# A change to a kernel

A Trainium2 kernel in raw Bass. Each change is traced through the code before it is run; then its result is given, and at the end why.

## The inputs

From the reference program:

~~~python
kernel_name = 'mk_decoder_postln_d1_seqx_r8_95b9ea'
~~~

The reference program's inputs, by name, type and shape:

~~~text
x: float32 [16, 56, 256]
ctx_2048: float32 [16, 1500, 256]
mask_BxS2_ik0: int32 [16, 1500]
L0_attn_Wq: float32 [256, 256]
L0_attn_bq: float32 [256]
L0_attn_Wk: float32 [256, 128]
L0_attn_bk: float32 [128]
L0_attn_Wv: float32 [256, 128]
L0_attn_bv: float32 [128]
L0_attn_Wo: float32 [256, 256]
L0_attn_bo: float32 [256]
L0_attn_Wr: float32 [256, 16]
L0_attn_br: float32 [16]
L0_xattn_Wq: float32 [256, 256]
L0_xattn_bq: float32 [256]
L0_xattn_Wk: float32 [256, 256]
L0_xattn_bk: float32 [256]
L0_xattn_Wv: float32 [256, 256]
L0_xattn_bv: float32 [256]
L0_xattn_Wo: float32 [256, 256]
L0_xattn_bo: float32 [256]
L0_xattn_ln_gamma: float32 [256]
L0_xattn_ln_beta: float32 [256]
L0_xattn_residual_scale: float32 []
L0_ffn_weight_up: float32 [1024, 256]
L0_ffn_weight_down: float32 [256, 1024]
L0_ffn_norm_weight: float32 [256]
L0_ffn_gamma: float32 [256]
~~~

## The kernel

This version passes the check below. Parts that the changes do not touch are left out, as marked.

~~~python
from contextlib import ExitStack
import numpy as np
import concourse.bass as bass
from concourse import mybir
F32 = mybir.dt.float32
F32R = mybir.dt.float32r
BF16 = mybir.dt.bfloat16
I32 = mybir.dt.int32
ALU = mybir.AluOpType
ACT = mybir.ActivationFunctionType
AX = mybir.AxisListType
B, SEQ, D = 16, 56, 256
CTX = 1500
NH, HD = 16, 16
NKV = 8
HID = 1024
TOPK = SEQ // 2
TILES = B // 2
G3 = 4
GROUPS = TILES // G3
SLOT = 64
KD = D // 128
CT = 125
NT = CTX // CT
NCH = 3
CH = CTX // NCH
TPC = NT // NCH
QUAD = 4 * SEQ
# ... lines 29 to 34 left out
MAGIC = 1.5 * 2.0 ** 23
QB = 127.0
R_BQK, R_BO1, R_BO2, R_LNG, R_LNB, R_NW, R_FG = 0, 384, 640, 896, 1152, 1408, 1664
R_ALL = 1920
C_BV1, C_BQ2, C_BK2, C_BV2, C_BR, C_RS = 0, 2, 6, 8, 10, 11
# ... lines 40 to 45 stand in the diff
    shape = list(ap.shape)
    shape[axis] = n
    return ap.to_broadcast(shape)
def build(nc, x, xT, ctxT, mask, w_qk, w_v, w_r, w_o, w_q2, w_k2, w_v2, w_o2, w_up, w_down,
          rows, cols, consts, out):
    with ExitStack() as ctx:
        def sb(name, shape, dt=F32):
            return ctx.enter_context(nc.sbuf_tensor(name, shape, dt))
        def sem(name):
            return ctx.enter_context(nc.semaphore(name))
        SC = ctx.enter_context(nc.psum_tensor("SC", [128, 2, 2, 512], F32))
        ACC = ctx.enter_context(nc.psum_tensor("ACC", [128, 2, 512], F32))
        W0 = ctx.enter_context(nc.psum_tensor("W0", [128, 512], F32))
        W1 = ctx.enter_context(nc.psum_tensor("W1", [128, 512], F32))
        W = [W0, W1]
        Wb = [w[:, :].bitcast(BF16) for w in W]
        kc = sb("kc", [128, K_ALL])
# ... lines 63 to 67 left out
        rc = sb("rc", [128, R_ALL])
        cc = sb("cc", [128, C_ALL])
        ident_b = sb("ident_b", [128, 128], BF16)
# ... lines 71 to 77 stand in the diff
            for o, n in ((0, 384), (384, 128), (512, 32), (544, D), (800, 512)))
        wo2 = sb("wo2", [128, KD, D])
        wk_hi = sb("wk_hi", [128, KD, D], F32R)
        wk_lo = sb("wk_lo", [128, KD, D], F32R)
        wv_hi = sb("wv_hi", [128, KD, D], F32R)
        wv_lo = sb("wv_lo", [128, KD, D], F32R)
        wup = sb("wup", [128, KD, HID], BF16)
        wdn = sb("wdn", [128, HID // 128, D], F32R)
        wsum = sb("wsum", [128, 2])
        wscale = sb("wscale", [128, 2])
# ... lines 88 to 90 left out
        rs = sb("rs", [128, 1])
        mscale = sb("mscale", [CT, B * NT])
        mbias = sb("mbias", [CT, B * NT])
        x1_all = sb("x1_all", [128, TILES, D])
        q2_all = sb("q2_all", [128, TILES, 4, 128])
        oT_all = q2_all[:, :, 0:KD, :].rearrange("p t j n -> p j t n")
# ... lines 97 to 109 left out
        pT = sb("pT", [128, NKV, 128])
        vbd = sb("vbd", [128, 2, NKV, 32])
        raw = [v2[i][:, :, :].rearrange("p a n -> p (a n)") for i in range(2)]
        at = [0]
        def cut(n):
            i, o = at[0] // (NT * D), at[0] % (NT * D)
            if o + n > NT * D:
                i, o = i + 1, 0
            at[0] = i * NT * D + o + n
            return raw[i][:, o:o + n]
        early_at = [0]
        def cut_early(n):
            early_at[0] += n
            assert early_at[0] <= 8 * CTX
            return early[:, early_at[0] - n:early_at[0]]
# ... lines 125 to 151 left out
        T1[0].kbd, T1[0].pT, T1[0].vbd = kbd, pT, vbd
        T1[1].kbd = cut_early(2 * NKV * SEQ).rearrange("p (b n) -> p b n", b=2)
        T1[1].pT = cut_early(NKV * 128).rearrange("p (g n) -> p g n", g=NKV)
        T1[1].vbd = cut_early(2 * NKV * 32).rearrange("p (b g n) -> p b g n", b=2, g=NKV)
        er = cut(64)
        sg = [cut(SEQ + 4) for _ in range(3)]
        m8 = cut(8)
        negm = sb("negm", [128, SEQ], BF16)
        drop = cut_early(NH * SEQ // 2).bitcast(BF16).rearrange("p (h k) -> p h k", h=NH)
# ... lines 161 to 175 stand in the diff
        wk_raw, wv_raw = (raw[0][:, 2 * HID + 512 * i:2 * HID + 512 * i + 512] for i in range(2))
        mski = kbd[0:CT, 0, 0:B * NT].bitcast(I32)
        accm, denm = kbd[:, 0, :], kbd[:, 1, :]
        acc_own, den_own, rec_own = (
            pT[:, :, :].rearrange("p g n -> p (g n)")[:, 128 * i:128 * i + 2 * SEQ] for i in range(3))
# ... lines 181 to 248 left out
        v_ready = sem("v_ready")
# ... lines 250 to 260 left out
        den_read = sem("den_read")
        den_folded = sem("den_folded")
        rec_ready = sem("rec_ready")
        o2_ready = sem("o2_ready")
# ... lines 265 to 271 stand in the diff
        xqT_ready = sem("xqT_ready")
        xqT_copied = sem("xqT_copied")
        up_ready = sem("up_ready")
        z_ready = sem("z_ready")
# ... lines 276 to 279 left out
        dn_ready = sem("dn_ready")
        dn_read = sem("dn_read")
# ... lines 282 to 284 left out
        def _(sp):
            sp.dma_start(kc[:, :], consts).then_inc(const_in, 16)
            sp.dma_start(cc[:, :], cols).then_inc(const_in, 16)
            sp.dma_start(rc[:, :], rows.partition_broadcast(128)).then_inc(const_in, 16)
# ... lines 289 to 293 left out
            sp.dma_start(wo2[:, :, :], w_o2.rearrange("(k p) n -> p k n", p=128)).then_inc(wself_in, 16)
# ... lines 295 to 341 left out
        def _(te):
# ... lines 343 to 347 left out
            def stage1(r, u, phase):
# ... lines 349 to 394 left out
                elif phase == 4:
                    te.wait_ge(pTa_copied, t + 1)
                    te.wait_ge(pTb_copied, t + 1)
                    for g in range(NKV):
                        for b in range(2):
                            c = 128 * (g // 4) + SLOT * b
                            mm = te.matmul(m.W[0][32 * (g % 4):32 * (g % 4) + 32, c:c + SLOT], m.vbd[:, b, g, :],
                                           m.pT[:, g, SLOT * b:SLOT * b + SLOT], start=True, stop=True)
                    mm.then_inc(oT_ready, 1)
                elif phase == 5:
                    te.wait_ge(oT_copied, t * 2 + 2)
                    for k in range(KD):
                        mm = te.matmul(m.W[1][:, 0:D], m.oT[:, k, :], wo[:, k, :], start=k == 0, stop=k == KD - 1)
                    mm.then_inc(o1_ready, 1)
                elif phase == 6:
                    te.wait_ge(x1_ready, t * 2 + 2)
                    for j in range(KD):
                        mm = te.transpose(m.W[0][:, 128 * j:128 * j + 128], m.y1[:, 128 * j:128 * j + 128], ident)
                    mm.then_inc(x1T_ready, 1)
                elif phase == 7:
                    te.wait_ge(x1T_copied, t + 1)
                    for q in range(4):
                        for k in range(KD):
                            mm = te.matmul(m.W[1][:, 128 * q:128 * q + 128], wq2[:, k, 128 * q:128 * q + 128],
                                           m.x1T[:, k, :], start=k == 0, stop=k == KD - 1)
                    mm.then_inc(q2_ready, 1)
# ... lines 421 to 424 left out
            def pair(r, more):
# ... lines 426 to 435 left out
                stage1(0, u, 0)
            with te.Fori(0, TILES // 2 - 1) as r:
                pair(r, True)
# ... lines 439 to 445 stand in the diff
                    te.wait_ge(chi_ready, m * NCH + (c + 1))
                    te.wait_ge(clo_ready, m * NCH + (c + 1))
                if r < 2:
                    if not first:
                        te.wait_ge(v_ready, m * NT + (TPC * c + r - 1))
                    n = 0
                    for wi, ci in three:
                        w = (wk_hi, wk_lo)[wi]
                        for kk in range(KD):
                            mm = te.matmul(W[r][:, 0:CH], w[:, kk, 128 * r:128 * r + 128],
                                           cparts[ci][:, c, kk, :], start=n == 0, stop=n == 5)
                            n += 1
                    mm.then_inc(w_ready[r], 1)
                else:
                    for bank in range(2):
                        i = 2 * (r - 2) + bank
                        if r == 2:
                            te.wait_ge(k_ready, m * (2 * NCH) + (2 * c + bank + 1))
                        else:
# ... lines 465 to 470 stand in the diff
                            for kk in range(KD):
                                mm = te.matmul(W[bank][0:CT, 0:D], cparts[ci][:, c, kk, CT * i:CT * i + CT],
                                               w[:, kk, :], start=n == 0, stop=n == 5)
                                n += 1
                        mm.then_inc(w_ready[bank], 1)
            def scores(n, par, i, prev):
# ... lines 477 to 482 left out
                for q in range(4):
                    for part in range(2):
                        mm = te.matmul(SC[0:CT, i % 2, q // 2, QUAD * (q % 2):QUAD * (q % 2) + QUAD],
                                       kst[par][:, q, CT * i:CT * i + CT], qbd[par][part][:, q, :, :],
                                       start=part == 0, stop=part == 1)
                mm.then_inc(s2_ready, 1)
            def weigh(n, par, i, prev=False):
                te.wait_ge(p2_clip, n * NT + (i + 1))
                te.wait_ge(v_ready, n * NT + (i + 1))
                if i == 0 and prev:
                    te.wait_ge(acc_read, n)
                for q in range(4):
                    mm = te.matmul(ACC[64 * (q % 2):64 * (q % 2) + 64, q // 2, 0:QUAD],
                                   v2[par][0:CT, i, 64 * q:64 * q + 64],
                                   p2[i % 3][:, QUAD * q:QUAD * q + QUAD],
                                   start=i == 0, stop=i == NT - 1)
                mm.then_inc(pv_done, 1)
            def denominators(n, project):
                te.wait_ge(p2_added, n * (NT - 1) + (NT - 1))
                if project:
                    te.wait_ge(v_ready, n * NT + (2 * NT + 1))
                for q in range(4):
# ... lines 505 to 540 stand in the diff
                    te.wait_ge(h_ready, g * G3 + (i - 1))
                for j in range(2):
                    for k in range(KD):
                        mm = te.matmul(SC[:, i % 2, j, :], xqT[:, i, k, :], wup[:, k, 512 * j:512 * j + 512],
                                       start=k == 0, stop=k == KD - 1)
                mm.then_inc(up_ready, 1)
            def turn(g, i):
                te.wait_ge(h_ready, g * G3 + (i + 1))
                for hh in range(2):
                    if i >= 1:
                        te.wait_ge(hTlo_ready, g * (2 * G3) + (2 * i + hh - 1))
                    for k in range(4):
                        mm = te.transpose(ACC[:, hh, 128 * k:128 * k + 128],
                                          th[i][:, 512 * hh + 128 * k:512 * hh + 128 * k + 128], ident)
                    mm.then_inc(hT_ready, 1)
            def down(g, i):
                if i >= 2:
                    te.wait_ge(dn_read, g * G3 + (i - 1))
                for part, ready in ((0, hThi_ready), (1, hTlo_ready)):
                    for hh in range(2):
                        te.wait_ge(ready, g * (2 * G3) + (2 * i + hh + 1))
                        for k in range(4 * hh, 4 * hh + 4):
                            mm = te.matmul(W[i % 2][:, 0:D], hT[i % 2][part][:, k, :],
# ... lines 564 to 576 stand in the diff
                        for k in range(KD):
                            o = 128 * (KD * (i % 2) + k)
                            mm = te.transpose(Wb[pair][:, o:o + 128], xq[:, i, 128 * k:128 * k + 128], ident_b[:, :])
                    mm.then_inc(xqT_ready, 1)
# ... lines 581 to 588 left out
        def _(se):
            def stage1(r, u, phase):
                t, m = r * 2 + u, T1[u]
                if phase == 0:
                    se.wait_ge(rv_ready, t + 1)
# ... lines 594 to 596 left out
                elif phase == 1:
                    se.wait_ge(qT_ready, t + 1)
                    se.copy(m.qT.rearrange("p j n -> p (j n)"), m.W[0][:, 0:256]).then_inc(qT_copied, 1)
                elif phase == 2:
                    se.wait_ge(s1_sub, t * 2 + 2)
                    se.activation(m.pe3, m.pe3, ACT.Exp, scale=SCALE).then_inc(p1_exp, 1)
# ... lines 603 to 605 left out
                elif phase == 4:
                    se.wait_ge(oT_ready, t + 1)
                    for j in range(2):
                        se.activation(m.oT[:, j, :], m.W[0][:, 128 * j:128 * j + 128], ACT.Identity,
                                      bias=cc[:, C_BV1 + j:C_BV1 + j + 1]).then_inc(oT_copied, 1)
# ... lines 611 to 613 left out
                elif phase == 6:
                    se.wait_ge(q2_ready, t + 1)
                    for q in range(4):
                        se.activation(q2_all[:, bass.ds(t, 1), q, :].rearrange("p o n -> p (o n)"),
                                      m.W[1][:, 128 * q:128 * q + 128], ACT.Identity,
                                      bias=cc[:, C_BQ2 + q:C_BQ2 + q + 1]).then_inc(q2_copied, 1)
            se.wait_ge(set_cols, 2)
            def pair(r, more):
# ... lines 622 to 635 left out
            def evacuate(m, par, k, item0, item1):
                c, r = k // TPC, k % TPC
                if r < 2:
                    bank, item = ((0, item0 + (3 * c + 1)), (1, item1 + (3 * c + 1)))[r]
                    se.wait_ge(w_ready[bank], item)
                    for h in range(2):
                        se.activation(kst[par][64 * h:64 * h + 64, 2 * r + h, CH * c:CH * c + CH],
                                      W[bank][64 * h:64 * h + 64, 0:CH], ACT.Identity,
                                      bias=cc[64 * h:64 * h + 64, C_BK2 + r:C_BK2 + r + 1])\
                          .then_inc(khi_ready, 1)
                else:
                    for bank, item in ((0, item0), (1, item1)):
# ... lines 648 to 654 stand in the diff
                    se.wait_ge(p2_added, n * (NT - 1) + max(i - 3, 1))
                elif prev:
                    se.wait_ge(pv_done, n * NT + (i - 2))
                    se.wait_ge(p2_added, n * (NT - 1) + (i - 2))
                col = n * NT + i
                se.activation(p2[i % 3].rearrange("p (a n) -> p a n", a=2),
                              SC[0:CT, i % 2, :, 0:HQ], ACT.Exp,
                              bias=mbias[:, bass.ds(col, 1)], scale=mscale[:, bass.ds(col, 1)])\
# ... lines 663 to 671 stand in the diff
            for k in range(NT):
# ... lines 673 to 690 stand in the diff
                            Wb[pair][:, 0:512]).then_inc(xqT_copied, 1)
                for i in range(G3 + 1):
# ... lines 693 to 699 stand in the diff
                        for hh in range(2):
                            se.wait_ge(hT_ready, g * (2 * G3) + (2 * (i - 1) + hh + 1))
                            se.copy(hT[(i - 1) % 2][0][:, 4 * hh:4 * hh + 4, :].rearrange("p k n -> p (k n)"),
                                    ACC[:, hh, :]).then_inc(hThi_ready, 1)
        @block.gpsimd
        def _(ge):
            ge.memset(ones[:, :], 1.0).then_inc(set_ones, 1)
            ge.memset(ones_b[:, :], 1.0).then_inc(set_ones, 1)
            ge.memset(half[:, :], -0.5).then_inc(set_ones, 1)
            ge.wait_ge(set_ones, 3)
            def dropped(r):
                ge.wait_ge(negm_ready, r + 1)
                ge.tensor_tensor(drop, spread(negm[:, :], 1, NH), spread(dh, 2, SEQ), ALU.mult)\
                  .then_inc(drop_ready, 1)
            def root(r):
                for u in range(2):
                    ge.wait_ge(y1_veps, r * 2 + (u + 1))
                    ge.tensor_tensor(T1[u].rstd, T1[u].veps, half[:, 0:1], ALU.pow).then_inc(y1_rstd, 1)
            dropped(0)
            with ge.Fori(0, TILES // 2 - 1) as r:
                root(r)
                dropped(r + 1)
            root(TILES // 2 - 1)
            def split_low(m, par, c):
# ... lines 724 to 731 stand in the diff
                        split_low(n + 2, par, 0)
                    if i == 8 and prep1:
                        split_low(n + 2, par, 1)
                    if i >= 1:
                        ge.wait_ge(p2_clip, n * NT + (i + 1))
                        if i == 1:
                            ge.wait_ge(den_ready, n + 1)
                        if i >= 2:
                            ge.wait_ge(p2_added, n * (NT - 1) + (i - 1))
                        first = p2[0] if i == 1 else psum2
                        ge.tensor_tensor(psum2, first, p2[i % 3], ALU.add)\
                          .then_inc(p2_added, 1)
            for c in range(NCH):
# ... lines 745 to 759 stand in the diff
            ve.tensor_copy(ident_b[:, :], ident)
            ve.memset(mark[:, :], 0.0)
            ve.tensor_scalar(nbr[:, :], cc[:, C_BR:C_BR + 1], -1.0, None, ALU.mult).then_inc(set_cols, 1)
            ve.tensor_scalar(rs[:, :], cc[:, C_RS:C_RS + 1], 0.0, 0.3, ALU.max, ALU.min).then_inc(set_cols, 1)
            ve.tensor_scalar(mbias[:, :], mski, 0.5, None, ALU.is_gt).then_inc(set_mask, 1)
            ve.wait_ge(set_mask, 1)
            ve.tensor_scalar(mscale[:, :], mbias[:, :], SCALE, None, ALU.mult)
            ve.tensor_scalar(mbias[:, :], mbias[:, :], CLIP, -CLIP, ALU.mult, ALU.add).then_inc(set_mask, 1)
            for hi, lo, r, arrived in ((wk_hi, wk_lo, wk_raw, wk_in), (wv_hi, wv_lo, wv_raw, wv_in)):
# ... lines 769 to 771 left out
                ve.wait_ge(wkv_split, 1 if r is None else (1 if hi is wk_hi else 3))
                ve.tensor_tensor(lo[:, :, :], r, hi[:, :, :].bitcast(F32), ALU.subtract).then_inc(wkv_split, 1)
# ... lines 774 to 778 left out
            ve.tensor_scalar(wscale[:, :], W0[:, 0:2], 1.0 / (D * HID), 1e-8, ALU.mult, ALU.max)\
              .then_inc(wq_mean, 1)
            ve.wait_ge(wq_mean, 1)
            ve.reciprocal(winv[:, :], wscale[:, :]).then_inc(wq_inv, 1)
            ve.tensor_scalar(sgam[:, :], rc[:, R_FG:R_FG + D], wscale[:, 1:2], None, ALU.mult)
            ve.wait_ge(wq_inv, 1)
            for i, (r, o) in enumerate(((up_raw, wup), (down_raw, wdn))):
                ve.tensor_scalar(r, r, winv[:, i:i + 1], MAGIC, ALU.mult, ALU.add).then_inc(wq_scaled, 1)
                ve.wait_ge(wq_scaled, i + 1)
                ve.tensor_scalar(r, r, -MAGIC, 1.0, ALU.add, ALU.min).then_inc(wq_round, 1)
# ... lines 789 to 797 stand in the diff
                    ve.wait_ge(qk_ready, t + 1)
                    ve.tensor_tensor(m.qk, m.P[0][:, 0:384], rc[:, R_BQK:R_BQK + 384], ALU.add).then_inc(qk_biased, 1)
                    ve.wait_ge(qk_biased, t + 1)
# ... lines 801 to 803 left out
                    ve.tensor_tensor(c3, q3, spread(cos, 1, 24), ALU.mult).then_inc(rope_cos, 1)
# ... lines 805 to 811 left out
                    ve.tensor_tensor(m.qkr, m.qkr, m.rcos, ALU.add).then_inc(roped, 1)
                elif phase == 1:
                    ve.wait_ge(er_ready, t + 1)
                    for b in range(2):
                        ve.tensor_tensor(
# ... lines 817 to 819 left out
                            spread(spread(dj, 2, HD), 1, NKV), ALU.mult).then_inc(vbd_ready, 1)
                elif phase == 2:
                    ve.wait_ge(x_in[u], r * 16 + 16)
                    ve.tensor_tensor(m.xb, m.xt, rc[:, R_BO1:R_BO1 + D], ALU.add).then_inc(xb_ready, 1)
# ... lines 824 to 939 left out
            def finish(n, t, b, part):
# ... lines 941 to 943 left out
                elif part == 1:
# ... lines 945 to 947 left out
                    only_own(denm, W0[:, 0:HQ].rearrange(h4, a=2, h=4)).then_inc(den_read, 1)
                    wait_apart(den_read, n + 1)
                    fold(den_own, denm).then_inc(den_folded, 1)
                elif part == 2:
                    ve.wait_ge(den_folded, n + 1)
                    ve.reciprocal(rec_own, den_own).then_inc(rec_ready, 1)
                else:
                    ve.wait_ge(acc_folded, n + 1)
                    ve.wait_ge(rec_ready, n + 1)
                    ve.tensor_tensor(oT_all[:, :, bass.ds(t, 1), SLOT * b:SLOT * b + SEQ].rearrange(
                                         "p a o q -> p (a o) q"),
# ... lines 959 to 965 stand in the diff
                if i == 0 and next0:
                    split_high(n + 1, 1 - b, 2)
                if i == 4 and next1:
                    split_high(n + 2, b, 0)
                if i == 8 and next1:
                    split_high(n + 2, b, 1)
                if next0:
                    if 5 <= i < 9:
                        queries(n + 1, t if b == 0 else t + 1, 1 - b, 1 - b, i - 5)
                    keys_low(n + 1, 1 - b, i)
# ... lines 976 to 987 stand in the diff
                queries(0, 0, 0, 0, s)
            for k in range(NT):
                keys_low(0, 0, k)
            for c in range(2):
                ve.wait_ge(v_ready, TPC * (c + 1))
# ... lines 993 to 1068 stand in the diff
                        ve.scalar_tensor_tensor(th[i].rearrange("p (a n) -> p a n", a=2),
                                                th[i].rearrange("p (a n) -> p a n", a=2), 1.0,
                                                SC[:, i % 2, :, :], ALU.add, ALU.mult).then_inc(h_ready, 1)
                    if 1 <= i <= G3:
                        hi, lo = hT[(i - 1) % 2]
                        if i >= 3:
                            ve.wait_ge(dn_ready, g * G3 + (i - 2))
                        for hh in range(2):
                            ks = slice(4 * hh, 4 * hh + 4)
                            ve.wait_ge(hThi_ready, g * (2 * G3) + (2 * (i - 1) + hh + 1))
                            ve.tensor_tensor(lo[:, ks, :].rearrange("p k n -> p (k n)"), ACC[:, hh, :],
                                             hi[:, ks, :].bitcast(F32).rearrange("p k n -> p (k n)"),
# ... lines 1081 to 1102 stand in the diff
    import concourse.bacc as bacc
    from concourse.bass_utils import run_bass_kernel_spmd
    a = {k: np.asarray(v) for k, v in inputs.items()}
    def padded(rows):
        o = np.zeros((B, SLOT, rows.shape[-1]), np.float32)
        o[:, :SEQ] = rows
        return o.reshape(TILES, 2 * SLOT, rows.shape[-1])
    order = np.concatenate([np.arange(HD) + HD * h for j in range(2) for h in range(j, NH, 2)])
    x = padded(a["x"])
    quads = np.concatenate([np.arange(64 * q, 64 * q + 64) for q in range(4) for _ in range(2)])
# ... lines 1113 to 1169 left out
~~~

## The check

Each version is built for the chip and then run in the instruction-level simulator with its race detector on. The run must end, and the outputs must be finite and agree with the reference within bounds. A version can fail by a data race, a semaphore race, a deadlock, NaN or inf, wrong values, a read of memory that it has not written, or a refusal by the build. The simulator fills memory that was never written with NaN and refuses most reads of bytes that still belong to an earlier tile.

## Change 1, to the kernel above

~~~diff
--- before.py
+++ after.py
@@ -40,6 +40,9 @@
 C_ALL = 12
 K_ID, K_D8, K_D4, K_DJ, K_DH, K_COS, K_SIN = 0, 128, 136, 140, 142, 158, 174
 K_ALL = 190
+FRONT_AT = 6
+FRONT_OPS = 21
+POWER_OPS = (3, 9, 12)
 LAG = 4
 def spread(ap, axis, n):
     ap = ap.unsqueeze(axis)
@@ -71,7 +74,7 @@
         ones = sb("ones", [128, 64])
         ones_b = sb("ones_b", [128, 64], BF16)
         half = sb("half", [128, G3])
-        mark = sb("mark", [1, 2])
+        mark = sb("mark", [1, 256])
         pbuf = sb("pbuf", [128, 4 * 2 * HQ])
         wqk, wv, wr, wo, wq2 = (
             pbuf[:, KD * o:KD * (o + n)].rearrange("p (k n) -> p k n", k=KD)
@@ -161,15 +164,24 @@
         at[0] = 0
         early_at[0] = 0
         wide = G3 * D
-        oTb = cut_early(KD * G3 * 128).rearrange("p (j n) -> p j n", j=KD)
-        xb3, dl, x2, xn = (cut_early(wide).rearrange("p (i n) -> p i n", i=G3) for _ in range(4))
+        xb3, x2 = (cut_early(wide).rearrange("p (i n) -> p i n", i=G3) for _ in range(2))
         xq = cut_early(wide // 2).bitcast(BF16).rearrange("p (i n) -> p i n", i=G3)
         xqT = cut_early(wide // 2).bitcast(BF16).rearrange("p (i j n) -> p i j n", i=G3, j=KD)
         th = [cut_early(HID) for _ in range(G3)]
         stats3 = cut(6 * G3).rearrange("p (i n) -> p i n", i=G3)
         mv3 = cut(2 * G3).rearrange("p (i n) -> p i n", i=G3)
-        ssq3, eps3, rstd3, amax3, rmax3, s5 = (cut(G3) for _ in range(6))
-        bo2rs = cut(D)
+        eps3, rstd3 = (cut(G3) for _ in range(2))
+        xq_all = sb("xq_all", [128, TILES, D], BF16)
+        s5_all = sb("s5_all", [128, TILES])
+        oTb = sb("oTb", [128, KD, 128])
+        f_small = sb("f_small", [128, 13])
+        f_stats, f_mv = f_small[:, 0:6], f_small[:, 6:8]
+        f_eps, f_rstd, f_ssq, f_amax, f_rmax = (f_small[:, 8 + i:9 + i] for i in range(5))
+        pT_flat = pT[:, :, :].rearrange("p g n -> p (g n)")
+        vbd_flat = vbd[:, :, :, :].rearrange("p b g n -> p (b g n)")
+        f_dl, f_xb = pT_flat[:, 3 * 128:3 * 128 + D], pT_flat[:, 3 * 128 + D:3 * 128 + 2 * D]
+        f_x2, f_xn = vbd_flat[:, 0:D], vbd_flat[:, D:2 * D]
+        bo2rs = sb("bo2rs", [128, D])
         hT = [[c[:, :, :, :].rearrange("p c k n -> p (c k n)")[:, HID * i:HID * i + HID].rearrange(
             "p (k n) -> p k n", k=8) for c in (chi, clo)] for i in range(2)]
         up_raw, down_raw = (raw[i][:, 0:2 * HID] for i in range(2))
@@ -265,7 +277,11 @@
         bo2_scaled = sem("bo2_scaled")
         o3_biased = sem("o3_biased")
         d3_ready = sem("d3_ready")
-        d3_steps = sem("d3_steps")
+        d3_read = sem("d3_read")
+        f3_steps = sem("f3_steps")
+        x2_ready = sem("x2_ready")
+        x2_stats = sem("x2_stats")
+        x2_aggr = sem("x2_aggr")
         v3_ready = sem("v3_ready")
         pow_done = sem("pow_done")
         xq_ready = sem("xq_ready")
@@ -439,7 +455,7 @@
             pair(TILES // 2 - 1, False)
             three = ((0, 0), (0, 1), (1, 0))
             cparts = (chi, clo)
-            def kv_piece(m, k, prev=False):
+            def kv_piece(m, k, prev=False, front=None):
                 c, r = k // TPC, k % TPC
                 first = isinstance(m, int) and m == 0 and c == 0
                 if r == 0:
@@ -465,6 +481,8 @@
                             te.wait_ge(v_ready, m * NT + (TPC * c + bank + 1))
                         if r == 3 and c == 0 and bank == 0 and prev:
                             te.wait_ge(den_read, m - 1)
+                        if k == 7 and bank == 0 and front is not None:
+                            te.wait_ge(d3_read, front + 1)
                         n = 0
                         for wi, ci in three:
                             w = (wv_hi, wv_lo)[wi]
@@ -505,36 +523,46 @@
                     mm = te.matmul(W0[64 * (q % 2):64 * (q % 2) + 64, QUAD * (q // 2):QUAD * (q // 2) + QUAD],
                                    ones[0:CT, :], psum2[:, QUAD * q:QUAD * q + QUAD], start=True, stop=True)
                 mm.then_inc(den_ready, 1)
-            def step(n, par, i, project, prev):
+            def out_project(tile):
+                te.wait_ge(o3_biased, tile * 2 + 2)
+                for k in range(KD):
+                    mm = te.matmul(W0[:, 0:D], oTb[:, k, :], wo2[:, k, :], start=k == 0, stop=k == KD - 1)
+                mm.then_inc(d3_ready, 1)
+            def step(n, par, i, project, prev, front=None):
                 scores(n, par, i, prev)
                 if project:
-                    kv_piece(n + 1, i, prev)
+                    kv_piece(n + 1, i, prev, front)
                 if i >= 2:
                     weigh(n, par, i - 2, prev)
                 elif prev:
                     weigh(n - 1, 1 - par, NT - 2 + i)
                 if i == 2 and prev:
                     denominators(n - 1, project)
-            def batch(n, par, project, project_next):
+                if i == 6 and front is not None:
+                    te.wait_ge(v_ready, n * NT + (NT + 5))
+                    out_project(front)
+            def batch(n, par, project, project_next, front=None):
                 for i in range(LAG, NT):
-                    step(n, par, i, project, True)
+                    step(n, par, i, project, True, front)
                 for i in range(LAG):
                     step(n + 1, 1 - par, i, project_next, True)
             for k in range(NT):
                 kv_piece(0, k)
             for i in range(LAG):
                 step(0, 0, i, True, False)
-            with te.Fori(0, TILES - 1) as t:
-                batch(t * 2, 0, True, True)
+            batch(0, 0, True, True)
+            batch(1, 1, True, True)
+            with te.Fori(1, TILES - 1) as t:
+                batch(t * 2, 0, True, True, front=t - 1)
                 batch(t * 2 + 1, 1, True, True)
-            batch(B - 2, 0, True, False)
+            batch(B - 2, 0, True, False, front=TILES - 2)
             for i in range(LAG, NT):
                 step(B - 1, 1, i, False, True)
             weigh(B - 1, 1, NT - 2)
             weigh(B - 1, 1, NT - 1)
             denominators(B - 1, False)
-            te.wait_ge(o2_ready, B)
             te.wait_ge(wq_done, 2)
+            out_project(TILES - 1)
             def up(g, i):
                 te.wait_ge(xqT_copied, g * 2 + (i // 2 + 1))
                 if i >= 2:
@@ -564,13 +592,6 @@
                                            wdn[:, k, :], start=part == 0 and k == 0, stop=part == 1 and k == 7)
                 mm.then_inc(dn_ready, 1)
             with te.Fori(0, GROUPS) as g:
-                te.wait_ge(o3_biased, g * 2 + 2)
-                for i in range(G3):
-                    for k in range(KD):
-                        mm = te.matmul(SC[:, 0, i // 2, D * (i % 2):D * (i % 2) + D],
-                                       oTb[:, k, 128 * i:128 * i + 128], wo2[:, k, :],
-                                       start=k == 0, stop=k == KD - 1)
-                mm.then_inc(d3_ready, 1)
                 for pair in range(2):
                     te.wait_ge(xq_ready, g * 2 + (pair + 1))
                     for i in (2 * pair, 2 * pair + 1):
@@ -648,7 +669,12 @@
                         se.wait_ge(w_ready[bank], item + (3 * c + r))
                         se.copy(v2[par][0:CT, TPC * c + 2 * (r - 2) + bank, :], W[bank][0:CT, 0:D])\
                           .then_inc(v_ready, 1)
-            def step(n, par, i, project, prev):
+            def bias_sums(tile):
+                se.wait_ge(o2_ready, tile * 2 + 2)
+                for j in range(KD):
+                    se.activation(oTb[:, j, :], oT_all[:, j, bass.ds(tile, 1), :].rearrange("p o n -> p (o n)"),
+                                  ACT.Identity, bias=cc[:, C_BV2 + j:C_BV2 + j + 1]).then_inc(o3_biased, 1)
+            def step(n, par, i, project, prev, front=None):
                 se.wait_ge(s2_ready, n * NT + (i + 1))
                 if i >= 3:
                     se.wait_ge(pv_done, n * NT + (i - 2))
@@ -663,9 +689,11 @@
                   .then_inc(p2_exp, 1)
                 if project:
                     evacuate(n + 1, 1 - par, i, n * 9 + 9, n * 9 + 9)
-            def batch(n, par, project, project_next):
+                if i == 4 and front is not None:
+                    bias_sums(front)
+            def batch(n, par, project, project_next, front=None):
                 for i in range(LAG, NT):
-                    step(n, par, i, project, True)
+                    step(n, par, i, project, True, front)
                 for i in range(LAG):
                     step(n + 1, 1 - par, i, project_next, True)
             se.wait_ge(set_mask, 2)
@@ -673,18 +701,16 @@
                 evacuate(0, 0, k, 0, 0)
             for i in range(LAG):
                 step(0, 0, i, True, False)
-            with se.Fori(0, TILES - 1) as t:
-                batch(t * 2, 0, True, True)
+            batch(0, 0, True, True)
+            batch(1, 1, True, True)
+            with se.Fori(1, TILES - 1) as t:
+                batch(t * 2, 0, True, True, front=t - 1)
                 batch(t * 2 + 1, 1, True, True)
-            batch(B - 2, 0, True, False)
+            batch(B - 2, 0, True, False, front=TILES - 2)
             for i in range(LAG, NT):
                 step(B - 1, 1, i, False, True)
-            se.wait_ge(o2_ready, B)
+            bias_sums(TILES - 1)
             with se.Fori(0, GROUPS) as g:
-                for j in range(KD):
-                    se.activation(oTb[:, j, :].rearrange("p (t n) -> p t n", t=G3),
-                                  oT_all[:, j, bass.ds(g * G3, G3), :], ACT.Identity,
-                                  bias=cc[:, C_BV2 + j:C_BV2 + j + 1]).then_inc(o3_biased, 1)
                 for pair in range(2):
                     se.wait_ge(xqT_ready, g * 2 + (pair + 1))
                     se.copy(xqT[:, 2 * pair:2 * pair + 2, :, :].rearrange("p i j n -> p (i j n)"),
@@ -693,7 +719,7 @@
                     if i < G3:
                         se.wait_ge(up_ready, g * G3 + (i + 1))
                         se.activation(th[i].rearrange("p (a n) -> p a n", a=2), SC[:, i % 2, :, :], ACT.Tanh,
-                                      scale=s5[:, i:i + 1]).then_inc(z_ready, 1)
+                                      scale=s5_all[:, bass.ds(g * G3 + i, 1)]).then_inc(z_ready, 1)
                     if i >= 1:
                         if i >= 3:
                             se.wait_ge(dn_ready, g * G3 + (i - 2))
@@ -724,8 +750,15 @@
                 ge.wait_ge(chi_ready, m * NCH + (c + 1))
                 ge.tensor_tensor(clo[:, c, :, :], craw[:, (par * NCH + c) % 2, :, :], chi[:, c, :, :].bitcast(F32), ALU.subtract)\
                   .then_inc(clo_ready, 1)
-            def attend(n, par, prep0=True, prep1=True):
+            def front_power(tile, s):
+                ge.wait_ge(v3_ready, tile * 3 + (s + 1))
+                ge.tensor_tensor(f_rstd, f_eps, half[:, 0:1], ALU.pow).then_inc(pow_done, 1)
+            def attend(n, par, prep0=True, prep1=True, front=None):
                 for i in range(NT):
+                    if front is not None:
+                        for s, at_op in enumerate(POWER_OPS):
+                            if at_op == i - FRONT_AT + NT * par:
+                                front_power(front, s)
                     if i == 0 and prep0:
                         split_low(n + 1, 1 - par, 2)
                     if i == 4 and prep1:
@@ -745,15 +778,18 @@
                 split_low(0, 0, c)
             split_low(1, 1, 0)
             split_low(1, 1, 1)
-            with ge.Fori(0, TILES - 1) as t:
-                attend(t * 2, 0)
-                attend(t * 2 + 1, 1)
-            attend(B - 2, 0, prep1=False)
-            attend(B - 1, 1, prep0=False, prep1=False)
+            attend(0, 0)
+            attend(1, 1)
+            with ge.Fori(1, TILES - 1) as t:
+                attend(t * 2, 0, front=t - 1)
+                attend(t * 2 + 1, 1, front=t - 1)
+            attend(B - 2, 0, prep1=False, front=TILES - 2)
+            attend(B - 1, 1, prep0=False, prep1=False, front=TILES - 2)
+            for s in range(3):
+                front_power(TILES - 1, s)
             with ge.Fori(0, GROUPS) as g:
-                for s in range(4):
-                    ge.wait_ge(v3_ready, g * 4 + (s + 1))
-                    ge.tensor_tensor(rstd3, eps3, half[:, :], ALU.pow).then_inc(pow_done, 1)
+                ge.wait_ge(v3_ready, g + (3 * TILES + 1))
+                ge.tensor_tensor(rstd3, eps3, half[:, :], ALU.pow).then_inc(pow_done, 1)
         @block.vector
         def _(ve):
             ve.wait_ge(const_in, 64)
@@ -789,9 +825,11 @@
                 ve.wait_ge(wq_round, i + 1)
                 ve.tensor_scalar(o[:, :, :].rearrange("p k n -> p (k n)"), r, -1.0, None, ALU.max)\
                   .then_inc(wq_done, 1)
+            marks = [0]
             def wait_apart(semaphore, value):
+                marks[0] += 1
                 ve.wait_ge(semaphore, value)
-                ve.tensor_copy(mark[:, 1:2], mark[:, 0:1])
+                ve.tensor_copy(mark[:, marks[0]:marks[0] + 1], mark[:, 0:1])
             def stage1(r, u, phase):
                 t, m = r * 2 + u, T1[u]
                 if phase == 0:
@@ -959,7 +997,69 @@
                                      acc_own.rearrange("p (a q) -> p a q", a=2),
                                      rec_own.rearrange("p (a q) -> p a q", a=2), ALU.mult)\
                       .then_inc(o2_ready, 1)
-            def step(n, t, b, i, next0, next1, prev=None):
+            counted = [op not in (0, *POWER_OPS) for op in range(FRONT_OPS)]
+            per_tile = sum(counted)
+            def front(op, tile):
+                row = {name: rc[:, name:name + D] for name in (R_LNG, R_LNB, R_NW)}
+                mean, var = f_mv[:, 0:1], f_mv[:, 1:2]
+                x1 = x1_all[:, bass.ds(tile, 1), :].rearrange("p o n -> p (o n)")
+                before = tile * per_tile + sum(counted[:op])
+                if op == 0:
+                    ve.wait_ge(d3_ready, tile + 1)
+                elif op == 1:
+                    ve.wait_ge(d3_read, tile + 1)
+                elif op in (2, 8, 11, 18, 19, 20):
+                    wait_apart(f3_steps, before)
+                else:
+                    ve.wait_ge(f3_steps, before)
+                if op in (6, 10, 13):
+                    ve.wait_ge(pow_done, tile * 3 + ((6, 10, 13).index(op) + 1))
+                if op == 0:
+                    ins = ve.scalar_tensor_tensor(f_dl, W0[:, 0:D], rs[:, :], bo2rs[:, :], ALU.mult, ALU.add)
+                elif op == 1:
+                    ins = ve.bn_stats(f_stats, f_dl)
+                elif op == 2:
+                    ins = ve.bn_aggr(f_mv, f_stats)
+                elif op == 3:
+                    ins = ve.tensor_scalar(f_eps, var, 1e-5, None, ALU.add)
+                elif op == 4:
+                    ins = ve.scalar_tensor_tensor(f_dl, f_dl, mean, row[R_LNG], ALU.subtract, ALU.mult)
+                elif op == 5:
+                    ins = ve.tensor_tensor(f_xb, x1, row[R_LNB], ALU.add)
+                elif op == 6:
+                    ins = ve.scalar_tensor_tensor(f_x2, f_dl, f_rstd, f_xb, ALU.mult, ALU.add)
+                elif op == 7:
+                    ins = ve.bn_stats(f_stats, f_x2)
+                elif op == 8:
+                    ins = ve.bn_aggr(f_mv, f_stats)
+                elif op == 9:
+                    ins = ve.tensor_scalar(f_eps, var, 1e-5, None, ALU.add)
+                elif op == 10:
+                    ins = ve.tensor_scalar(f_x2, f_x2, mean, f_rstd, ALU.subtract, ALU.mult)
+                elif op == 11:
+                    ins = ve.tensor_tensor_reduce(f_xn, f_x2, f_x2, 1.0, 0.0, ALU.mult, ALU.add, f_ssq)
+                elif op == 12:
+                    ins = ve.tensor_scalar(f_eps, f_ssq, 1.0 / D, 1e-6, ALU.mult, ALU.add)
+                elif op == 13:
+                    ins = ve.scalar_tensor_tensor(f_xn, f_x2, f_rstd, row[R_NW], ALU.mult, ALU.mult)
+                elif op == 14:
+                    ins = ve.tensor_reduce(f_amax, f_xn, AX.X, ALU.max, apply_absolute_value=True)
+                elif op == 15:
+                    ins = ve.tensor_scalar(f_amax, f_amax, 1e-8, None, ALU.max)
+                elif op == 16:
+                    ins = ve.reciprocal(f_rmax, f_amax)
+                elif op == 17:
+                    ins = ve.tensor_scalar(f_xn, f_xn, QB, f_rmax, ALU.mult, ALU.mult)
+                elif op == 18:
+                    ins = ve.tensor_scalar(xq_all[:, bass.ds(tile, 1), :].rearrange("p o n -> p (o n)"), f_xn,
+                                           MAGIC, -MAGIC, ALU.add, ALU.add)
+                elif op == 19:
+                    ins = ve.tensor_scalar(s5_all[:, bass.ds(tile, 1)], f_amax, 0.5 / QB, wscale[:, 0:1],
+                                           ALU.mult, ALU.mult)
+                else:
+                    ins = ve.tensor_copy(x1, f_x2)
+                ins.then_inc(d3_read if op == 0 else v3_ready if op in POWER_OPS else f3_steps, 1)
+            def step(n, t, b, i, next0, next1, prev=None, op=None, tile=None):
                 ve.wait_ge(p2_exp, n * NT + (i + 1))
                 ve.tensor_scalar(p2[i % 3], p2[i % 3], EXP_MAX, EXP_MIN, ALU.min, ALU.max)\
                   .then_inc(p2_clip, 1)
@@ -976,12 +1076,16 @@
                 if prev is not None:
                     for part in {1: (0,), 2: (1,), 3: (2, 3)}.get(i, ()):
                         finish(n - 1, *prev, part)
-            def batch(n, t, b, next0, next1, next2):
+                if tile is not None and 0 <= op < FRONT_OPS:
+                    front(op, tile)
+            def batch(n, t, b, next0, next1, next2, tile=None):
                 t1, b1 = (t, 1) if b == 0 else (t + 1, 0)
                 for i in range(LAG, NT):
-                    step(n, t, b, i, next0, next1)
+                    step(n, t, b, i, next0, next1, None, NT * b + i - FRONT_AT, tile)
                 for i in range(LAG):
-                    step(n + 1, t1, b1, i, next1, next2, prev=(t, b))
+                    step(n + 1, t1, b1, i, next1, next2, (t, b), NT * (b + 1) + i - FRONT_AT, tile)
+            ve.tensor_scalar(bo2rs[:, :], rc[:, R_BO2:R_BO2 + D], rs[:, :], None, ALU.mult).then_inc(bo2_scaled, 1)
+            ve.wait_ge(bo2_scaled, 1)
             for c in range(NCH):
                 split_high(0, 0, c)
             for s in range(4):
@@ -993,76 +1097,26 @@
                 split_high(1, 1, c)
             for i in range(LAG):
                 step(0, 0, 0, i, True, True)
-            with ve.Fori(0, TILES - 1) as t:
-                batch(t * 2, t, 0, True, True, True)
-                batch(t * 2 + 1, t, 1, True, True, True)
-            batch(B - 2, TILES - 1, 0, True, False, False)
+            batch(0, 0, 0, True, True, True)
+            batch(1, 0, 1, True, True, True)
+            with ve.Fori(1, TILES - 1) as t:
+                batch(t * 2, t, 0, True, True, True, t - 1)
+                batch(t * 2 + 1, t, 1, True, True, True, t - 1)
+            batch(B - 2, TILES - 1, 0, True, False, False, TILES - 2)
             for i in range(LAG, NT):
-                step(B - 1, TILES - 1, 1, i, False, False)
+                step(B - 1, TILES - 1, 1, i, False, False, None, NT + i - FRONT_AT, TILES - 2)
+            for op in range(2 * NT - FRONT_AT, FRONT_OPS):
+                front(op, TILES - 2)
             for part in range(4):
                 finish(B - 1, TILES - 1, 1, part)
-            K3 = 20
-            ve.tensor_scalar(bo2rs, rc[:, R_BO2:R_BO2 + D], rs[:, :], None, ALU.mult).then_inc(bo2_scaled, 1)
-            ve.wait_ge(bo2_scaled, 1)
+            for op in range(FRONT_OPS):
+                front(op, TILES - 1)
             def stage3(g):
-                done = [0]
-                tiles = range(G3)
-                def then(ins, apart=False):
-                    done[0] += 1
-                    ins.then_inc(d3_steps, 1)
-                    (wait_apart if apart else ve.wait_ge)(d3_steps, g * K3 + done[0])
-                def moments(v, s, with_stats=True):
-                    if with_stats:
-                        for i in tiles:
-                            last = ve.bn_stats(stats3[:, i, :], v[:, i, :])
-                        then(last, apart=True)
-                    for i in tiles:
-                        last = ve.bn_aggr(mv3[:, i, :], stats3[:, i, :])
-                    then(last)
-                    ve.tensor_scalar(eps3, mv3[:, :, 1], 1e-5, None, ALU.add).then_inc(v3_ready, 1)
-                def row(name):
-                    return rc[:, name:name + D]
-                ve.tensor_tensor(xb3, x1_all[:, bass.ds(g * G3, G3), :], spread(row(R_LNB), 1, G3), ALU.add)
-                ve.wait_ge(d3_ready, g + 1)
-                then(ve.scalar_tensor_tensor(
-                    dl, SC[:, 0, :, :].rearrange("p a (i n) -> p (a i) n", i=2), rs[:, :],
-                    spread(bo2rs, 1, G3), ALU.mult, ALU.add), apart=True)
-                moments(dl, 0)
-                for i in tiles:
-                    last = ve.scalar_tensor_tensor(dl[:, i, :], dl[:, i, :], mv3[:, i, 0:1], row(R_LNG),
-                                                   ALU.subtract, ALU.mult)
-                then(last)
-                ve.wait_ge(pow_done, g * 4 + 1)
-                for i in tiles:
-                    last = ve.scalar_tensor_tensor(x2[:, i, :], dl[:, i, :], rstd3[:, i:i + 1], xb3[:, i, :],
-                                                   ALU.mult, ALU.add)
-                then(last, apart=True)
-                moments(x2, 1)
-                ve.wait_ge(pow_done, g * 4 + 2)
-                for i in tiles:
-                    last = ve.tensor_scalar(x2[:, i, :], x2[:, i, :], mv3[:, i, 0:1], rstd3[:, i:i + 1],
-                                            ALU.subtract, ALU.mult)
-                then(last, apart=True)
-                for i in tiles:
-                    last = ve.tensor_tensor_reduce(xn[:, i, :], x2[:, i, :], x2[:, i, :], 1.0, 0.0,
-                                                   ALU.mult, ALU.add, ssq3[:, i:i + 1])
-                then(last)
-                ve.tensor_scalar(eps3, ssq3, 1.0 / D, 1e-6, ALU.mult, ALU.add).then_inc(v3_ready, 1)
-                ve.wait_ge(pow_done, g * 4 + 3)
-                for i in tiles:
-                    last = ve.scalar_tensor_tensor(xn[:, i, :], x2[:, i, :], rstd3[:, i:i + 1], row(R_NW),
-                                                   ALU.mult, ALU.mult)
-                then(last, apart=True)
-                then(ve.tensor_reduce(amax3, xn, AX.X, ALU.max, apply_absolute_value=True))
-                then(ve.tensor_scalar(amax3, amax3, 1e-8, None, ALU.max))
-                then(ve.reciprocal(rmax3, amax3))
-                for i in tiles:
-                    last = ve.tensor_scalar(xn[:, i, :], xn[:, i, :], QB, rmax3[:, i:i + 1], ALU.mult, ALU.mult)
-                then(last)
-                ve.tensor_scalar(s5, amax3, 0.5 / QB, wscale[:, 0:1], ALU.mult, ALU.mult)
+                last_row = TILES * per_tile
                 for pair in range(2):
-                    ve.tensor_scalar(xq[:, 2 * pair:2 * pair + 2, :], xn[:, 2 * pair:2 * pair + 2, :],
-                                     MAGIC, -MAGIC, ALU.add, ALU.add).then_inc(xq_ready, 1)
+                    wait_apart(f3_steps, last_row)
+                    ve.tensor_copy(xq[:, 2 * pair:2 * pair + 2, :],
+                                   xq_all[:, bass.ds(g * G3 + 2 * pair, 2), :]).then_inc(xq_ready, 1)
                 for i in range(G3 + 2):
                     if i < G3:
                         ve.wait_ge(z_ready, g * G3 + (i + 1))
@@ -1081,22 +1135,27 @@
                                              ALU.subtract).then_inc(hTlo_ready, 1)
                     if i >= 2:
                         j = i - 2
-                        ve.wait_ge(dn_ready, g * G3 + (j + 1))
-                        ve.scalar_tensor_tensor(xb3[:, j, :], W[j % 2][:, 0:D], s5[:, j:j + 1],
+                        wait_apart(dn_ready, g * G3 + (j + 1))
+                        ve.scalar_tensor_tensor(xb3[:, j, :], W[j % 2][:, 0:D], s5_all[:, bass.ds(g * G3 + j, 1)],
                                                 sgam[:, :], ALU.mult, ALU.mult).then_inc(dn_read, 1)
-                        ve.wait_ge(dn_read, g * G3 + (j + 1))
-                        then(ve.scalar_tensor_tensor(x2[:, j, :], x2[:, j, :], 2.0, xb3[:, j, :],
-                                                     ALU.mult, ALU.add), apart=True)
-                        last = ve.bn_stats(stats3[:, j, :], x2[:, j, :])
-                then(last, apart=True)
-                moments(x2, 3, with_stats=False)
-                wait_apart(pow_done, g * 4 + 4)
-                for i in tiles:
+                        wait_apart(dn_read, g * G3 + (j + 1))
+                        ve.scalar_tensor_tensor(
+                            x2[:, j, :], x1_all[:, bass.ds(g * G3 + j, 1), :].rearrange("p o n -> p (o n)"),
+                            2.0, xb3[:, j, :], ALU.mult, ALU.add).then_inc(x2_ready, 1)
+                        wait_apart(x2_ready, g * G3 + (j + 1))
+                        ve.bn_stats(stats3[:, j, :], x2[:, j, :]).then_inc(x2_stats, 1)
+                wait_apart(x2_stats, g * G3 + G3)
+                for i in range(G3):
+                    last = ve.bn_aggr(mv3[:, i, :], stats3[:, i, :])
+                last.then_inc(x2_aggr, 1)
+                ve.wait_ge(x2_aggr, g + 1)
+                ve.tensor_scalar(eps3, mv3[:, :, 1], 1e-5, None, ALU.add).then_inc(v3_ready, 1)
+                wait_apart(pow_done, g + (3 * TILES + 1))
+                for i in range(G3):
                     last = ve.tensor_scalar(x1_all[:, bass.ds(g * G3 + i, 1), :].rearrange("p o n -> p (o n)"),
                                             x2[:, i, :], mv3[:, i, 0:1], rstd3[:, i:i + 1],
                                             ALU.subtract, ALU.mult)
                 last.then_inc(y3_ready, 1)
-                assert done[0] == K3, done[0]
             with ve.Fori(0, GROUPS) as g:
                 stage3(g)
 def kernel(**inputs):
~~~

### Trace

1. Hunks in order.
   - Constants: `FRONT_AT=6`, `FRONT_OPS=21`, `POWER_OPS=(3,9,12)`.
   - `mark` grows to `[1, 256]`.
   - Buffers: `dl`, `xn` and the small group vectors go. `xq_all`, `s5_all`, `oTb`, `f_small` and `bo2rs` become their own SBUF tensors. `f_dl`, `f_xb` lie in `pT`; `f_x2`, `f_xn` lie in `vbd`.
   - Semaphores: `d3_steps` goes; `d3_read`, `f3_steps`, `x2_ready`, `x2_stats`, `x2_aggr` come.
   - TensorE: `out_project(tile)` into W0 at step 6 of even batches; `kv_piece` waits on `d3_read` at k=7; the group projection into SC goes, as does the `o2_ready, B` wait.
   - ScalarE: `bias_sums(tile)` at step 4; Tanh scale from `s5_all`.
   - GpSimd: `front_power` inside `attend`; one power per group in stage 3.
   - VectorE: a column per `wait_apart`, `front(op, tile)` one op per step, a shorter `stage3`.

2. Space. New bytes per partition: `xq_all` 8·256·2 = 4096, `oTb` 1024, `bo2rs` 1024, `mark` +1016, `f_small` 52, `s5_all` 32: about 7.2 KB. Several declarations are left out, so no total can be formed; the verdict cannot rest on it. Semaphores grow by four net; their total is also not printed.

3. Do the aliases overlap live data? `pT` is 8·128 = 1024 floats. `acc_own`, `den_own`, `rec_own` take 0:112, 128:240, 256:368. `f_dl` is 384:640 and `f_xb` 640:896, so they are disjoint. `vbd` is 2·8·32 = 512 floats, exactly `f_x2` 0:256 and `f_xn` 256:512. The printed users of `vbd` are stage 1 only: PE's phase 4 reads. VectorE's first write there follows `d3_ready`, which PE raises far later. `f_small` columns: 0:6, 6:8, then 8 to 12, total 13. Fits.

4. Is W0 free when `out_project` writes it? TPC = 12/3 = 4. At k=6, c=1, r=2, so `kv_piece` fills W0 and W1 with V of batch n+1. ScalarE evacuates bank 0 first, and that increment is number (n+1)·12 + 5. PE waits `v_ready, n * NT + (NT + 5)`, the same number. The denominators' W0 use is at i=2, earlier, with its own `den_read` wait at k=3. Free.

5. Is W0 held until VectorE has read it? The next W0 writer is k=7 bank 0, which waits `d3_read, front + 1`; op 0 raises it once per tile. With t=1, n=2, tile 0: `d3_read` ≥ 1. With n=14, tile 6: ≥ 7. k=7 is met only by even batches carrying `front`. The matmul and the VectorE read are thus semaphore-separated on that bank, as the Trainium skill's PSUM page asks (guard by bank, at the completion of the producing instruction). Closed.

6. Can steps 4 to 7 form a cycle? ScalarE step 4 of batch 2t waits `o2_ready` ≥ 2t. `finish(2t-1)` part 3 runs at VectorE step i=3 of batch 2t, giving the 2t-th increment. PE `out_project` needs that `bias_sums` and ScalarE's evacuation k=6, whose matmuls precede it on PE. VectorE op 0 falls at i=6 (0·12+6−6 = 0) and waits `d3_ready`, raised at PE's step 6. PE step 7 then needs `d3_read` from VectorE step 6; VectorE step 6 needs only the step-6 exp. No cycle on the printed lines.

7. Do the op numbers line up over batches? Even batch, i=4..11: op −2..5. Its tail, i=0..3 with 12(b+1): op 6..9. Odd batch i=4..11: 10..17. Its tail: 18, 19, 20, 21, with 21 refused. All 21 run once for tile t−1. At the end: batch B−2 gives up to 9, the explicit loop 10..17, `range(18, 21)` the rest, for tile 6; then tile 7 all at once. PE, ScalarE and VectorE all serve tiles 0..5 in the loop, 6 in batch B−2, 7 afterwards.

8. GpSimd places: op 3 at par 0 i=9; op 9 at par 1 i=3; op 12 at par 1 i=6. VectorE runs op 3 at batch 2t step 9, op 9 at 2t+1 step 3, op 12 at step 6. GpSimd waits at the head of its step for the end of VectorE's same step. VectorE's clip i needs `p2_exp` i, which needs `p2_added` only to about i−2, made by earlier GpSimd steps. At step 3 VectorE also runs `finish`, fed by the denominators of n−1, whose additions are complete. The consumers op 6, 10, 13 come at least one step after. No deadlock.

9. Counts. `counted` leaves out 0, 3, 9, 12, so 17 per tile. op 2 waits 1, op 3 waits 2, op 6 waits 4 (1, 2, 4, 5), op 8 waits 6, op 10 waits 7, op 11 waits 8, op 13 waits 9, op 18 waits 14, op 20 waits 16. Each count covers the producer just before. op 1 relies on `d3_read`, raised by op 0's completion. `v3_ready` is 3·tile + s + 1, then 24 + g + 1; `pow_done` the same. Each semaphore is raised by one engine in order, so no foreign increment meets a wait.

10. Can GpSimd overwrite `f_rstd` early? Power 2 waits for op 9, which waited f3 count 7, including op 6's read. Power 3 waits for op 12, after count 9, including op 10. The next tile's first power follows op 3, long after op 13 is counted. `f_eps` is rewritten only after `pow_done` was seen. Safe.

11. Values: op 0 is W0·rs + bo2·rs; op 4 (dl−mean)·LNG; op 6 adds x1 + LNB; ops 7 to 10 normalise; 11 to 13 apply the RMS norm; 14 to 19 give amax, rounding and `s5`. The constants match the removed block. op 20 overwrites x1 with the normalised x2, after op 5 has read it. Stage 3 then forms 2·x1_all + xb3, as before. xq is stored bf16, integers up to 127, exact.

12. `oTb` reuse: `bias_sums(tile+1)` waits an `o2_ready` that VectorE raises after op 0 of tile, itself after `d3_ready`. PE's reads are finished. `bo2rs` and `wscale` are written before attention and waited (`bo2_scaled`, `wq_mean`). `rs` has `set_cols`, which ScalarE waits and VectorE hears of through later waits.

13. The removed `te.wait_ge(o2_ready, B)`: does `out_project(7)` overwrite unread denominators? `o3_biased` ≥ 16 follows ScalarE's `o2_ready` ≥ 16, which follows part 1's `den_read`. Covered.

14. Stage 3 without the SC projection. `up(0,0)` waits `xqT_copied`, issued by ScalarE after its last SC exp. For g=1, `turn` waited `h_ready` for all four tiles, so the VectorE reads of SC are over. The W0 transposes wait `xq_ready`, raised after `f3_steps` ≥ 136 in group 0 and after the `dn_read` waits in group 1. `s5_all` reaches ScalarE through `xq_ready`, PE and `up_ready`. `xq` is rewritten after `dn_ready`, so PE has read it. Ordered.

15. Legality. Every new VectorE operand has at most one PSUM tensor; `f_eps`, `f_rstd` and `half` on GpSimd are SBUF. Pointer scalars are fp32 pairs. Are dynamic pointer scalars like `s5_all[:, bass.ds(...)]` accepted? ScalarE already uses `mscale[:, bass.ds(col, 1)]`; on VectorE the Trainium skill does not say. Dynamic `tensor_scalar` and `tensor_copy` get `wait_apart`. ops 1, 7 and 14 use plain waits where the old code set them apart; no printed line shows that this matters. The `mark` columns: about 18 in fronts and 16 in stage 3; other call sites are partly left out, but 256 looks ample.

16. Weighing. No race, cycle or wrong value came out. The riskiest new access is `out_project` writing W0 between two V pieces; `te.wait_ge(v_ready, n * NT + (NT + 5))` and `te.wait_ge(d3_read, front + 1)` close it. What remains is a build refusal over space or an instruction form, neither shown. The forecast is a pass.

Verdict before the run: it passes the check (chance of passing: 75 in 100).

### Result

The version passed the check.

## Why change 1 passed

A near version failed with a data race:

~~~text
RaceCondition: Single-core race (core 0)
WRITE(mark) without proper synchronization with prior op WRITE(mark) which is DVE instruction #458, but this WRITE is only synchronized with DVE instructions through #457.
Prior Instruction I-5156 : DVE TensorCopy wait:S[den_read]>=R[DVE_tmp_5011] out=[dt.float32@mark_set+1:[[2, 1], [1, 1]]] in=[dt.float32@mark_set:[[2, 1], [1, 1]]] 
Current Instruction I-5161 : DVE TensorCopy wait:S[f3_steps]>=R[DVE_tmp_5158] out=[dt.float32@mark_set+1:[[2, 1], [1, 1]]] in=[dt.float32@mark_set:[[2, 1], [1, 1]]] 
~~~

From that version to this one:

~~~diff
--- before.py
+++ after.py
@@ -75,5 +75,5 @@
         ones_b = sb("ones_b", [128, 64], BF16)
         half = sb("half", [128, G3])
-        mark = sb("mark", [1, 2])
+        mark = sb("mark", [1, 256])
         pbuf = sb("pbuf", [128, 4 * 2 * HQ])
         wqk, wv, wr, wo, wq2 = (
@@ -826,7 +826,9 @@
                 ve.tensor_scalar(o[:, :, :].rearrange("p k n -> p (k n)"), r, -1.0, None, ALU.max)\
                   .then_inc(wq_done, 1)
+            marks = [0]
             def wait_apart(semaphore, value):
+                marks[0] += 1
                 ve.wait_ge(semaphore, value)
-                ve.tensor_copy(mark[:, 1:2], mark[:, 0:1])
+                ve.tensor_copy(mark[:, marks[0]:marks[0] + 1], mark[:, 0:1])
             def stage1(r, u, phase):
                 t, m = r * 2 + u, T1[u]
~~~

The place most easily broken is the marker copy in `wait_apart`. VectorE step `i = 2` runs `finish` part 1, which has `wait_apart(den_read, n + 1)`, and then one front op. There the op number is 12 + 2 − 6 = 8 or 24 + 2 − 6 = 20, and both are in `(2, 8, 11, 18, 19, 20)`, so another marker copy follows in the same step. The `f3_steps` count it waits for was raised by an earlier step, so it does not cover the `den_read` marker.

In the near version both copies wrote `mark[:, 1:2]`. The message names exactly these two: a TensorCopy waiting on `den_read`, DVE instruction #458, and one waiting on `f3_steps`, synchronized only through #457. #457 is likely the `only_own` that raises `den_read`. Whether the op was 8 or 20 is not named.

The rule follows the message: to the race detector, program order on VectorE does not order two writes of the same bytes; a wait or an explicit drain must cover the first. Here `mark[:, marks[0]:marks[0] + 1]` gives each traced call its own column, so the two copies are disjoint. A column inside a Fori is reused each trip; for front op 8, the next trip's wait follows op 7 of a later tile, past the old copy.

W0 is kept by `v_ready` before `out_project` and `d3_read` after it.

On a chip. No chip run of this version is shown, and a pass in the simulator leaves that open.

The trace in hindsight. The forecast was right, but step 15 treated the `mark` columns only as a capacity matter; the write-after-write pair that they separate was never examined. Steps 4 and 5 decided the W0 risk correctly, and the counts of step 9 (17 per tile, waits 1 to 16) recount correctly.

Step 5 is false in "k=7 is met only by even batches carrying `front`": every projecting batch runs `kv_piece` at k=7, for instance `batch(1, 1, True, True)`; only the `d3_read` wait is limited to batches with `front`. Step 6's "VectorE step 6 needs only the step-6 exp" is too narrow: op 0 in that step waits `d3_ready`, and the step also runs `queries` and `keys_low`, whose bodies are left out. Step 1's "the small group vectors go" is too broad: `eps3`, `rstd3`, `stats3` and `mv3` stay.

Step 2 and step 15's column total rested on left-out lines, and step 12 partly on unseen "later waits". The pass settles for the build the open space and instruction-form doubts of steps 2, 15 and 16.

To carry over. When ops that write a shared dummy location are interleaved with others on VectorE, check each adjacent pair of those writes for a wait that covers the first one, or give each call its own bytes.
